# A change to a kernel

A Trainium2 kernel in raw Bass. Each change is traced through the code before it is run; then its result is given, and at the end why.

## The inputs

From the reference program:

~~~python
kernel_name = 'mk_xattn_seq_d2_seqx_r4_306c3e'
~~~

The reference program's inputs, by name, type and shape:

~~~text
x: float32 [128, 128, 256]
ctx_1024: float32 [128, 128, 256]
L0_xattn_ln1_g: float32 [256]
L0_xattn_ln1_b: float32 [256]
L0_xattn_sa_wq: float32 [256, 256]
L0_xattn_sa_bq: float32 [256]
L0_xattn_sa_wk: float32 [256, 256]
L0_xattn_sa_bk: float32 [256]
L0_xattn_sa_wv: float32 [256, 256]
L0_xattn_sa_bv: float32 [256]
L0_xattn_sa_wo: float32 [256, 256]
L0_xattn_sa_bo: float32 [256]
L0_xattn_ln2_g: float32 [256]
L0_xattn_ln2_b: float32 [256]
L0_xattn_ca_wq: float32 [256, 256]
L0_xattn_ca_bq: float32 [256]
L0_xattn_ca_wk: float32 [256, 256]
L0_xattn_ca_bk: float32 [256]
L0_xattn_ca_wv: float32 [256, 256]
L0_xattn_ca_bv: float32 [256]
L0_xattn_ca_wo: float32 [256, 256]
L0_xattn_ca_bo: float32 [256]
L0_xattn_ln3_g: float32 [256]
L0_xattn_ln3_b: float32 [256]
L0_xattn_fc1_w: float32 [256, 1024]
L0_xattn_fc1_b: float32 [1024]
L0_xattn_fc2_w: float32 [1024, 256]
L0_xattn_fc2_b: float32 [256]
L1_xattn_trans_W: float32 [512, 256]
L1_xattn_trans_b: float32 [256]
~~~

## The kernel

This version passes the check below. Parts that the changes do not touch are left out, as marked.

~~~python
from contextlib import ExitStack
import numpy as np
import concourse.bass as bass
from concourse import mybir
F32 = mybir.dt.float32
F32R = mybir.dt.float32r
BF16 = mybir.dt.bfloat16
ALU = mybir.AluOpType
ACT = mybir.ActivationFunctionType
AX_X = mybir.AxisListType.X
P = 128
TILES = 128
E = 256
KC = E // P
H = 16
HD = E // H
FF = 1024
FC = FF // P
G = 4
M = 2
FP = FC // 2
U = 4
# ... lines 23 to 25 left out
def build(nc, d, out_d):
    ctx = ExitStack()
    with ctx:
        def sb(name, shape, dt=F32):
            return ctx.enter_context(nc.sbuf_tensor(name, shape, dt))
# ... lines 31 to 43 left out
        ones_r = sb("ones_r", [P, P], F32R)
        wshapes = {"sqk": (KC, 2 * E), "sv": (KC, E), "so": (KC, E), "ckv": (KC, 2 * E), "cq": (KC, E),
                   "co": (KC, E), "f1": (KC, FF), "f2": (FC, E), "t1": (KC, E), "t2": (KC, E)}
        w_hi = {k: sb(f"w_{k}_hi", [P, *v], F32R) for k, v in wshapes.items()}
        w_lo = {k: sb(f"w_{k}_lo", [P, *v], F32R) for k, v in wshapes.items()}
# ... lines 49 to 54 left out
        bias_cq = sb("bias_cq", [P, E])
        bias_co = sb("bias_co", [P, E])
        bias_f2 = sb("bias_f2", [P, E])
        bias_t = sb("bias_t", [P, E])
        bias_f1 = sb("bias_f1", [P, FC])
# ... lines 60 to 67 stand in the diff
        vaug = {"s": [sb("vaug_s", [P, H, 2 * HD])] * 2,
                "c": [sb(f"vaug_c{i}", [P, H, 2 * HD]) for i in range(2)]}
        kct_hi = sb("kct_hi", [P, G, P], F32R)
        kct_lo = sb("kct_lo", [P, G, P], F32R)
        skt_hi = sb("skt_hi", [P, G, P], F32R)
        skt_lo = sb("skt_lo", [P, G, P], F32R)
        tqk = sb("tqk", [P, 2 * E])
        qkf = sb("qkf", [P, 2 * E])
        tkc = sb("tkc", [P, E])
        kcf = sb("kcf", [P, E])
        tqc = sb("tqc", [P, E])
        qcf = sb("qcf", [P, E])
        rsin = sb("rsin", [P, 2 * E])
        kd = sb("kd", [P, H, 2, HD])
        kcd = sb("kcd", [P, H, 2, HD])
        x2t_hi = sb("x2t_hi", [P, KC, P], F32R)
        x2t_lo = sb("x2t_lo", [P, KC, P], F32R)
        h3t_hi = sb("h3t_hi", [P, KC, M * P], F32R)
        h3t_lo = sb("h3t_lo", [P, KC, M * P], F32R)
        hid = [sb(f"hid{i}", [P, 2, M * P]) for i in range(2)]
        hid_hi = sb("hid_hi", [P, FC, M * P], F32R)
        hid_lo = sb("hid_lo", [P, FC, M * P], F32R)
        x3 = sb("x3", [P, E])
        x3t_hi = sb("x3t_hi", [P, KC, P], F32R)
        x3t_lo = sb("x3t_lo", [P, KC, P], F32R)
# ... lines 93 to 96 left out
        fatt = fexp
        fatt_t = sb("fatt_t", [P, P])
# ... lines 99 to 105 stand in the diff
        stage = [pt["s"][:, :, :, :].rearrange("p b g q -> p (b g q)"), rows_in[:, :, :].rearrange("p r n -> p (r n)")]
        ln_brep = x2b_all[:, 0:3 * KC * P].rearrange("p (l k n) -> p l k n", l=3, k=KC)
        osb = dict.fromkeys("sc", sb("osb", [P, G, P]))
        rinv = {c: sb(f"rinv_{c}", [P, H]) for c in "sc"}
        att = dict.fromkeys("sc", sb("att", [P, H, HD]))
# ... lines 111 to 117 stand in the diff
        bst = [sb(f"bst{n}", [P, 6]) for n in range(3)]
        bmv = [sb(f"bmv{n}", [P, 2]) for n in range(3)]
# ... lines 120 to 126 stand in the diff
        st_scaled, st_split, st_cst, st_bmm, st_setup = sem("st_scaled"), sem("st_split"), sem("st_cst"), sem("st_bmm"), sem("st_setup")
        st_ones = sem("st_ones")
        st_hi, st_badd = sem("st_hi"), sem("st_badd")
# ... lines 130 to 136 stand in the diff
                 "fatt", "trfa", "fatt_t", "fy", "fpre", "ftan", "fout", "x2b")
        s = {n: sem("s_" + n) for n in names}
        per_chain = ("qs_hi", "qs_lo", "trq", "qt", "sc", "nm", "trm", "mdiag", "sct", "exp", "pv", "osb", "tro",
                     "rinv", "att", "tra", "at_hi", "at_lo", "y", "x", "xres")
        sc_ = {c: {n: sem(f"s_{c}_{n}") for n in per_chain} for c in "sc"}
        ln_s = [{n: sem(f"s_ln{k}_{n}") for n in ("st", "mv", "var", "rstd", "xhat")} for k in range(3)]
        BIAS_BANKS = [A0, A1, B0, C0, sc[:, 0, :]]
        F1_BANKS = [C0, B0, A0, A1]
# ... lines 145 to 148 left out
        def n(at, k=1):
            return U * at[0] + at[1] + k
        def need(eng, sm, count):
            if not isinstance(count, int) or count > 0:
                eng.wait_ge(sm, count)
# ... lines 154 to 187 left out
        def _(sp):
# ... lines 189 to 227 left out
            def slot(i, u):
                load((i, u + 3))
                f = tiles(i, u)[2]
                if live(f):
                    sp.wait_ge(s["fout"], n(f))
                    sp.dma_start(tile_of(out_d, f[0] * U + f[1]), o_out[f[1] % 2][:, :]).then_inc(st_o[f[1] % 2], 16)
# ... lines 234 to 240 left out
        def _(pe):
            pe.wait_ge(st_cst, 1)
            for m, j in enumerate(LN_JOBS):
                pe.wait_ge(ld_w[j % 2], 16 * (j // 2 + 1))
                raw, ln = wview(j)[0], wjobs[j][2]
                if wjobs[j][0] == "f1":
                    for c in range(FC):
                        for k in range(KC):
                            mm = pe.matmul(BIAS_BANKS[m][:, c:c + 1], raw[:, k, c * P:(c + 1) * P], ln_b[:, ln, k:k + 1],
                                           start=(k == 0), stop=(k == KC - 1))
                else:
                    for k in range(KC):
                        mm = pe.matmul(BIAS_BANKS[m][:, 0:E], ln_brep[:, ln, k, :], raw[:, k, :],
                                       start=(k == 0), stop=(k == KC - 1))
                mm.then_inc(st_bmm, 1)
# ... lines 256 to 260 left out
            def split3(out, a_hi, a_lo, b_hi, b_lo, k, first, last):
                pe.matmul(out, a_hi, b_hi, start=first, stop=False, skip_group_check=True)
                pe.matmul(out, a_hi, b_lo, start=False, stop=False, skip_group_check=True)
                return pe.matmul(out, a_lo, b_hi, start=False, stop=last, skip_group_check=True)
            def trx(at):
# ... lines 266 to 302 stand in the diff
                pe.wait_ge(sc_[c]["qs_hi"], n(at))
                pe.wait_ge(sc_[c]["qs_lo"], n(at))
                if c == "s":
                    pe.wait_ge(s["v_s"], n(at))
                    pe.wait_ge(s["cw"], n(at))
                flat = qs[c][:, :, :, :].rearrange("p h s e -> p (h s e)").bitcast(F32)
                transposes(bank_of[c]["q"], flat, G).then_inc(sc_[c]["trq"], 1)
            def trk(at):
                pe.wait_ge(s["kd"], n(at))
                pe.wait_ge(s["tkc"], n(at))
                pe.wait_ge(s["v_c"], n(at))
                transposes(A1, kd[:, :, :, :].rearrange("p h s e -> p (h s e)"), G).then_inc(s["trk"], 1)
            def trkc(at):
                pe.wait_ge(s["kcd"], n(at))
                pe.wait_ge(sc_["s"]["qt"], n(at))
                transposes(A0, kcd[:, :, :, :].rearrange("p h s e -> p (h s e)"), G).then_inc(s["trkc"], 1)
            def keys_of(c, at):
                return (skt_hi, skt_lo) if c == "s" else (kct_hi, kct_lo)
            def causal_mask(mask):
                for b in range(G):
                    pe.matmul(sc[:, b, :].rearrange("p (g k) -> p g k", g=G), ident_bf[:, :],
                              mask[:, :].unsqueeze(1).broadcast_to([P, G, P]), start=True, stop=False,
                              skip_group_check=True)
            def scores(c, at):
                kh = keys_of(c, at)[0]
                pe.wait_ge(sc_[c]["qt"], n(at))
                pe.wait_ge(s["skt_hi" if c == "s" else "kct_hi"], n(at))
                if c == "s":
                    need(pe, sc_["c"]["exp"], G * n(at, 0))
                else:
                    pe.wait_ge(sc_["s"]["exp"], G * n(at))
                if c == "s":
# ... lines 335 to 344 stand in the diff
                    pe.wait_ge(s["skt_hi"], n(at))
                    pe.wait_ge(s["skt_lo"], n(at))
                else:
                    pe.wait_ge(sc_["c"]["qt"], n(at))
                pe.transpose(bank_of[c]["m"][:, 0:P], nm[c][:, :, :].rearrange("p b g -> p (b g)").bitcast(F32),
                             ident[:, :]).then_inc(sc_[c]["trm"], 1)
            def scores_t(c, at):
                kh, kl = keys_of(c, at)
                pe.wait_ge(sc_[c]["mdiag"], n(at))
# ... lines 354 to 385 stand in the diff
                transposes(bank_of[c]["a"], att[c][:, :, :].rearrange("p h e -> p (h e)"), KC)\
                    .then_inc(sc_[c]["tra"], 1)
            def y(c, at):
                pe.wait_ge(sc_[c]["at_hi"], n(at))
                pe.wait_ge(sc_[c]["at_lo"], n(at))
                w = "so" if c == "s" else "co"
                for k in range(KC):
                    mm = split3(bank_of[c]["y"][:, 0:E], at_hi[c][:, k, :], at_lo[c][:, k, :], w_hi[w][:, k, :],
                                w_lo[w][:, k, :], k, k == 0, k == KC - 1)
# ... lines 395 to 404 stand in the diff
                pe.wait_ge(s["x2t_lo"], n(at))
                for k in range(KC):
                    mm = split3(B0[:, 0:E], x2t_hi[:, k, :], x2t_lo[:, k, :], w_hi["cq"][:, k, :],
                                w_lo["cq"][:, k, :], k, k == 0, k == KC - 1)
                mm.then_inc(s["qc"], 1)
            def trx3(at):
                pe.wait_ge(ln_s[2]["xhat"], n(at))
                transposes(B0, xhat[2][:, :], KC).then_inc(s["trx3"], 1)
            def f1(i, u):
                gd, k, f = group(i, u), (i, u - 1), (i, u - FUSE_LAG)
                if gd is None:
                    return
                pe.wait_ge(s["h3t_hi"], n(k))
# ... lines 418 to 426 stand in the diff
                                    w_lo["f1"][:, kk, c * P:(c + 1) * P], h3t_hi[:, kk, :], h3t_lo[:, kk, :],
                                    kk, kk == 0, kk == KC - 1)
                    if c % 2:
                        mm.then_inc(s["f1"], 1)
            def f2(at):
                j = at[1] % M
                gd = 2 * at[0] + at[1] // M + 1
                pe.wait_ge(s["hid_hi"], FP * gd)
                pe.wait_ge(s["hid_lo"], FP * gd)
                need(pe, s["fpre"], n(at, 0))
                for c in range(FC):
                    mm = split3(C0[:, 0:E], hid_hi[:, c, j * P:(j + 1) * P], hid_lo[:, c, j * P:(j + 1) * P],
                                w_hi["f2"][:, c, :], w_lo["f2"][:, c, :], c, c == 0, c == FC - 1)
                mm.then_inc(s["f2"], 1)
            def trf(at):
                pe.wait_ge(s["x3"], n(at))
                transposes(C0, x3[:, :], KC).then_inc(s["trf"], 1)
# ... lines 444 to 452 stand in the diff
                pe.wait_ge(s["fatt"], n(at))
                pe.transpose(C0[:, 0:P], fatt[:, :], ident[:, :]).then_inc(s["trfa"], 1)
            def fy(at):
                pe.wait_ge(s["fatt_t"], n(at))
                pe.wait_ge(s["cw"], n(at))
                pe.matmul(C0[:, 0:E], fatt_t[:, :], cw[at[1] % U][:, :], start=True, stop=False, skip_group_check=True)
                for k in range(KC):
                    mm = split3(C0[:, 0:E], x3t_hi[:, k, :], x3t_lo[:, k, :], w_hi["t1"][:, k, :],
                                w_lo["t1"][:, k, :], k, False, k == KC - 1)
                mm.then_inc(s["fy"], 1)
            def slot(i, u):
# ... lines 464 to 504 stand in the diff
                dve.memset(v[:, :, HD:2 * HD], 1.0)
            dve.memset(mhalf[:, :], -0.5)
# ... lines 507 to 513 left out
            dve.tensor_copy(ones_r[:, :], ones_f[:, :].broadcast_to([P, P]))
# ... lines 515 to 547 left out
            def ln1(at):
                if not live(at):
                    return
                dve.wait_ge(ld_x[at[1] % U], lds(at))
                need(dve, s["trx"], n(at, 0))
                layernorm(0, x_in[at[1] % U], at)
# ... lines 554 to 560 stand in the diff
                nh = width // HD
                for half in range(2):
                    w = dve.tensor_tensor(o[:, :, half, :], v[:, :, 1 - half, :],
                                          rope_s[:, half * 8:half * 8 + 8].unsqueeze(1).broadcast_to([P, nh, 8]),
                                          ALU.mult)
                w.then_inc(sig, 1)
            def bias_add(at, out, bank, bias, ready, signal):
                dve.wait_ge(ready, n(at))
                dve.tensor_tensor(out, bank, bias, ALU.add).then_inc(signal, 1)
            def rope(at, t, out, width, sig_t, sig_a, sig_b, sig_o, rsin_used, count):
                dve.wait_ge(sig_t, n(at))
                need(dve, rsin_used, count)
                rotate(rsin[:, 0:width], t[:, :], sig_b, width)
                dve.wait_ge(sig_b, n(at))
                dve.wait_ge(sig_a, n(at))
                dve.tensor_tensor(out[:, :], out[:, :], rsin[:, 0:width], ALU.add).then_inc(sig_o, 1)
            def v_s(at):
                need(dve, sc_["s"]["pv"], n(at, 0))
                dve.wait_ge(s["vcw"], n(at))
                dve.tensor_tensor(vaug["s"][at[1] % 2][:, :, 0:HD], A0[:, 0:E].rearrange("p (h e) -> p h e", e=HD),
                                  bias_sv[:, :].rearrange("p (h e) -> p h e", e=HD), ALU.add).then_inc(s["v_s"], 1)
            def v_c(at):
                need(dve, sc_["c"]["pv"], n(at, -1))
                dve.wait_ge(s["kvc"], n(at))
                dve.tensor_tensor(vaug["c"][at[1] % 2][:, :, 0:HD], A1[:, E:2 * E].rearrange("p (h e) -> p h e", e=HD),
                                  bias_ckv[:, E:2 * E].rearrange("p (h e) -> p h e", e=HD), ALU.add)\
                    .then_inc(s["v_c"], 1)
            def qs_lo(c, at):
                dve.wait_ge(sc_[c]["qs_hi"], n(at))
                src = (qkf[:, 0:E] if c == "s" else qcf[:, :]).rearrange("p (h e) -> p h e", e=HD)
                sub(qs[c][:, :, 1, :], src, qs[c][:, :, 0, :], sc_[c]["qs_lo"])
            def skt_lo_(at):
                dve.wait_ge(s["skt_hi"], n(at))
                sub(skt_lo[:, :, :], A1[:, :].rearrange("p (k q) -> p k q", q=P), skt_hi[:, :, :], s["skt_lo"])
            def kct_lo_(at):
# ... lines 596 to 604 stand in the diff
                                  dmask[:, :].unsqueeze(2).broadcast_to([P, G, P]), ALU.mult)\
                    .then_inc(sc_[c]["mdiag"], 1)
            def normalise(c, at):
                bank = bank_of[c]["o"][:, :].rearrange("p (h s) -> p h s", s=2 * HD)
                dve.wait_ge(sc_[c]["tro"], n(at))
                dve.reciprocal(rinv[c][:, :], bank[:, :, HD]).then_inc(sc_[c]["rinv"], 1)
                dve.wait_ge(sc_[c]["rinv"], n(at))
                dve.tensor_tensor(att[c][:, :, :], bank[:, :, 0:HD],
                                  rinv[c][:, :].unsqueeze(2).broadcast_to([P, H, HD]), ALU.mult)\
                    .then_inc(sc_[c]["att"], 1)
            def at_lo_(c, at):
                dve.wait_ge(sc_[c]["at_hi"], n(at))
                sub(at_lo[c][:, :, :], bank_of[c]["a"][:, 0:E].rearrange("p (k q) -> p k q", k=KC), at_hi[c][:, :, :],
                    sc_[c]["at_lo"])
            def residual(c, at):
                dst = x1 if c == "s" else x2
                dve.wait_ge(sc_[c]["xres"], n(at))
# ... lines 622 to 628 left out
            def x2t_lo_(at):
                dve.wait_ge(s["x2t_hi"], n(at))
                sub(x2t_lo[:, :, :], B0[:, 0:E].rearrange("p (k q) -> p k q", k=KC), x2t_hi[:, :, :], s["x2t_lo"])
            def h3t_lo_(at):
                j = at[1] % M
                dve.wait_ge(s["h3t_hi"], n(at))
# ... lines 635 to 643 left out
            def x3_(at):
                dve.wait_ge(s["f2"], n(at))
                dve.wait_ge(s["x2b"], n(at))
                need(dve, s["fout"], n(at, 0))
                dve.tensor_tensor(x3[:, :], C0[:, 0:E], x2b[at[1] % U][:, :], ALU.add).then_inc(s["x3"], 1)
            def x3t_lo_(at):
                dve.wait_ge(s["x3t_hi"], n(at))
                sub(x3t_lo[:, :, :], C0[:, 0:E].rearrange("p (k q) -> p k q", k=KC), x3t_hi[:, :, :], s["x3t_lo"])
            def fmax_(at):
                dve.wait_ge(s["fs"], n(at))
                dve.tensor_reduce(fmax[:, :], C0[:, 0:P], AX_X, ALU.max, negate=True).then_inc(s["fmax"], 1)
            def fatt_(at):
                dve.wait_ge(s["fexp"], n(at))
                dve.reciprocal(frec[:, :], fsum[:, :]).then_inc(s["frec"], 1)
                dve.wait_ge(s["frec"], n(at))
                dve.tensor_scalar(fatt[:, :], fexp[:, :], frec[:, 0:1], None, ALU.mult).then_inc(s["fatt"], 1)
            def fpre_(at):
                dve.wait_ge(s["fy"], n(at))
                need(dve, s["fout"], n(at, 0))
                dve.tensor_tensor(fpre[:, :], C0[:, 0:E], bias_t[:, :], ALU.add).then_inc(s["fpre"], 1)
            def slot(i, u):
# ... lines 665 to 700 stand in the diff
        @block.scalar
        def _(act):
            act.wait_ge(st_setup, 1)
            def copy(out, src, signal):
                act.copy(out, src).then_inc(signal, 1)
            def xc_hi(at):
# ... lines 707 to 713 stand in the diff
                src = (qkf[:, 0:E] if c == "s" else qcf[:, :]).rearrange("p (h e) -> p h e", e=HD)
                copy(qs[c][:, :, 0, :], src, sc_[c]["qs_hi"])
            def twice(dst, src, at, ready, used, signal):
                act.wait_ge(ready, n(at))
                need(act, used, n(at, 0))
                v = src.rearrange("p (h e) -> p h e", e=HD).unsqueeze(2).broadcast_to([P, H, 2, HD])
# ... lines 720 to 747 stand in the diff
                copy(osb[c][:, :, :].rearrange("p g q -> p (g q)"), bank_of[c]["pv"][:, :], sc_[c]["osb"])
            def at_hi_(c, at):
                act.wait_ge(sc_[c]["tra"], n(at))
                copy(at_hi[c][:, :, :], bank_of[c]["a"][:, 0:E].rearrange("p (k q) -> p k q", k=KC), sc_[c]["at_hi"])
            def x2t_hi_(at):
                act.wait_ge(s["trx2"], n(at))
                copy(x2t_hi[:, :, :], B0[:, 0:E].rearrange("p (k q) -> p k q", k=KC), s["x2t_hi"])
            def h3t_hi_(at):
                j = at[1] % M
                act.wait_ge(s["trx3"], n(at))
                if j == 0:
                    need(act, s["f1"], FP * (2 * at[0] + at[1] // M))
                copy(h3t_hi[:, :, j * P:(j + 1) * P], B0[:, 0:E].rearrange("p (k q) -> p k q", k=KC), s["h3t_hi"])
            def gelus(i, u):
# ... lines 762 to 764 left out
                for c in range(FC):
# ... lines 766 to 768 left out
                    act.activation(hid[c // 2 % 2][:, c % 2, :], F1_BANKS[c // 2][:, c % 2 * M * P:(c % 2 + 1) * M * P],
                                   ACT.Gelu_apprx_tanh, bias=bias_f1[:, c:c + 1]).then_inc(s["gelu"], 1)
            def x3t_hi_(at):
                act.wait_ge(s["trf"], n(at))
                copy(x3t_hi[:, :, :], C0[:, 0:E].rearrange("p (k q) -> p k q", k=KC), s["x3t_hi"])
            def fexp_(at):
                act.wait_ge(s["fmax"], n(at))
                act.activation(fexp[:, :], C0[:, 0:P], ACT.Exp, bias=fmax[:, 0:1], accum_out=fsum[:, :])\
                   .then_inc(s["fexp"], 1)
            def fatt_t_(at):
                act.wait_ge(s["trfa"], n(at))
                copy(fatt_t[:, :], C0[:, 0:P], s["fatt_t"])
            def ftan_(at):
                act.wait_ge(s["fpre"], n(at))
                act.activation(fpre[:, :], fpre[:, :], ACT.Tanh).then_inc(s["ftan"], 1)
            def slot(i, u):
# ... lines 785 to 811 stand in the diff
        def _(pool):
            pool.wait_ge(st_setup, 1)
            def cosines(at, out, t, width, ready, signal, used, used2):
                pool.wait_ge(ready, n(at))
                need(pool, used, n(at, 0))
                if used2:
                    need(pool, used2, n(at, 0))
# ... lines 819 to 822 left out
            def rstd_(k, at):
                if not live(at):
                    return
                q = ln_s[k]
                pool.wait_ge(q["mv"], n(at))
                pool.tensor_tensor(rstd[k][:, :], bmv[k][:, 1:2], eps_t[:, :], ALU.add).then_inc(q["var"], 1)
                pool.wait_ge(q["var"], n(at))
                pool.tensor_tensor(rstd[k][:, :], rstd[k][:, :], mhalf[:, :], ALU.pow).then_inc(q["rstd"], 1)
            def xres_s(at):
# ... lines 832 to 838 stand in the diff
                pool.wait_ge(sc_["s"]["x"], n(at))
                need(pool, sc_["c"]["x"], n(at, 0))
                pool.tensor_tensor(xres["c"][at[1] % 2][:, :], x1[:, :], bias_co[:, :], ALU.add)\
                    .then_inc(sc_["c"]["xres"], 1)
            def x2b_(at):
                pool.wait_ge(sc_["c"]["x"], n(at))
                need(pool, s["x3"], n(at, -3))
                pool.tensor_tensor(x2b[at[1] % U][:, :], x2[:, :], bias_f2[:, :], ALU.add).then_inc(s["x2b"], 1)
            def hid_hi_(i, u):
                gd = group(i, u)
                if gd is None:
                    return
                need(pool, s["f2"], n((i, u - FUSE_LAG)))
                for c in range(FP):
                    pool.wait_ge(s["gelu"], FC * (gd - 1) + 2 * c + 2)
                    pool.tensor_tensor(hid_hi[:, 2 * c:2 * c + 2, :], hid[c % 2][:, :, :],
                                       ones_f[:, :].unsqueeze(1).broadcast_to([P, 2, M * P]), ALU.mult).then_inc(s["hid_hi"], 1)
            def fout_(at):
                pool.wait_ge(s["ftan"], n(at))
                need(pool, st_o[at[1] % 2], 16 * (2 * at[0] + at[1] // 2))
                pool.tensor_tensor(o_out[at[1] % 2][:, :], fpre[:, :], x3[:, :], ALU.add).then_inc(s["fout"], 1)
            def slot(i, u):
# ... lines 861 to 875 stand in the diff
            steps(pool, slot)
def shape_constants():
# ... lines 878 to 901 left out
~~~

## The check

Each version is built for the chip and then run in the instruction-level simulator with its race detector on. The run must end, and the outputs must be finite and agree with the reference within bounds. A version can fail by a data race, a semaphore race, a deadlock, NaN or inf, wrong values, a read of memory that it has not written, or a refusal by the build. The simulator fills memory that was never written with NaN and refuses most reads of bytes that still belong to an earlier tile. The race detector takes semaphore waits and drains, with what follows from them, as order. Queue order serves between TensorE's matmuls and transposes, except in the row-tile case below; on another engine it does not order a compute instruction's write after an earlier compute instruction's read, whatever the distance. It also counts as data races, when nothing orders them, two engines on one PSUM bank and 32-partition quadrant, reads included; two matmuls from different row tiles of one tiling mode into one bank and quadrant; and two Pool instructions in which different Q7 cores both read or both write the same 16 partitions, the cores being counted from each operand's start partition. A wait on an engine's compute instruction covers its earlier compute instructions. Most reads of SBUF or PSUM bytes last written under another tensor's name are refused, padding included.

## Change 1, to the kernel above

~~~diff
--- before.py
+++ after.py
@@ -60,8 +60,10 @@
         rows_in = sb("rows_in", [P, 2 * U, E])
         x_in = [rows_in[:, i, :] for i in range(U)]
         c_in = [rows_in[:, U + i, :] for i in range(U)]
-        xct_hi = [sb(f"xct_hi{i}", [P, 2 * KC, P], F32R) for i in range(U)]
-        xct_lo = [sb(f"xct_lo{i}", [P, 2 * KC, P], F32R) for i in range(U)]
+        xt_hi = sb("xt_hi", [P, KC, P], F32R)
+        xt_lo = sb("xt_lo", [P, KC, P], F32R)
+        ct_hi = [sb(f"ct_hi{i}", [P, KC, P], F32R) for i in range(U)]
+        ct_lo = [sb(f"ct_lo{i}", [P, KC, P], F32R) for i in range(U)]
         cw = [sb(f"cw{i}", [P, E]) for i in range(U)]
         x2b_all = sb("x2b_all", [P, U * E])
         x2b = [x2b_all[:, i * E:(i + 1) * E] for i in range(U)]
@@ -99,7 +101,7 @@
         fpre = sb("fpre", [P, E])
         o_out = [sb(f"o_out{i}", [P, E]) for i in range(2)]
         qs = {c: sb(f"qs_{c}", [P, H, 2, HD], F32R) for c in "sc"}
-        qt = {c: sb(f"qt_{c}", [P, G, P], F32R) for c in "sc"}
+        qt = dict.fromkeys("sc", sb("qt", [P, G, G, P], F32R))
         nm = {c: sb(f"nm_{c}", [P, G, 32], F32R) for c in "sc"}
         mdiag = dict.fromkeys("sc", sb("mdiag", [P, G, P], F32R))
         pt = dict.fromkeys("sc", sb("pt", [P, G, G, P]))
@@ -111,7 +113,7 @@
         at_hi = dict.fromkeys("sc", sb("at_hi", [P, KC, P], F32R))
         at_lo = dict.fromkeys("sc", sb("at_lo", [P, KC, P], F32R))
         mask_f, mask_tf = osb["s"][:, 0, :], osb["s"][:, 1, :]
-        xres = {c: [sb(f"xres_{c}", [P, E])] * 2 for c in "sc"}
+        xres = {"s": [sb(f"xres_s{i}", [P, E]) for i in range(2)], "c": [sb("xres_c", [P, E])] * 2}
         x1 = sb("x1", [P, E])
         x2 = sb("x2", [P, E])
         xhat = [sb("xhat0", [P, E])] + [sb("xhat1", [P, E])] * 2
@@ -120,7 +122,7 @@
         rstd = [sb(f"rstd{n}", [P, 1]) for n in range(3)]
         sc = ctx.enter_context(nc.psum_tensor("sc", [P, G, 512], F32))
         A0, A1, B0, C0 = [ctx.enter_context(nc.psum_tensor(n, [P, 512], F32)) for n in ("A0", "A1", "B0", "C0")]
-        bank_of = {"s": {"q": A0, "m": A1, "pv": A0, "o": A1, "a": A0, "y": A1},
+        bank_of = {"s": {"q": A0, "m": A1, "pv": B0, "o": B0, "a": B0, "y": B0},
                    "c": {"q": B0, "m": B0, "pv": B0, "o": B0, "a": B0, "y": B0}}
         ld_w = [sem(f"ld_w{i}") for i in range(2)]
         ld_cst = sem("ld_cst")
@@ -130,7 +132,7 @@
         ld_x = [sem(f"ld_x{i}") for i in range(G)]
         ld_c = [sem(f"ld_c{i}") for i in range(G)]
         st_o = [sem(f"st_o{i}") for i in range(2)]
-        names = ("trx", "xc_hi", "xc_lo", "qk", "kvc", "vcw", "tqk", "r1", "r2", "qkf", "tkc", "r1k", "r2k", "kcf",
+        names = ("trx", "xt_hi", "xt_lo", "xc_hi", "xc_lo", "qk", "kvc", "vcw", "tqk", "r1", "r2", "qkf", "tkc", "r1k", "r2k", "kcf",
                  "v_s", "v_c", "cw", "kd", "kcd", "trk", "skt_hi", "skt_lo", "trkc", "kct_hi", "kct_lo",
                  "trx2", "x2t_hi", "x2t_lo", "qc", "tqc", "r1q", "r2q", "qcf", "trx3", "h3t_hi", "h3t_lo",
                  "f1", "gelu", "hid_hi", "hid_lo", "f2", "x3", "trf", "x3t_hi", "x3t_lo", "fs", "fmax", "fexp", "frec",
@@ -266,37 +268,39 @@
                 u = at[1]
                 pe.wait_ge(ln_s[0]["xhat"], n(at))
                 pe.wait_ge(ld_c[u % U], lds(at))
-                need(pe, sc_["s"]["at_hi"], n(at, 0))
-                need(pe, sc_["s"]["at_lo"], n(at, 0))
+                need(pe, s["kct_hi"], n(at, 0))
+                need(pe, s["kct_lo"], n(at, 0))
                 if u % M == 1:
                     need(pe, s["gelu"], FC * before(*at))
                 transposes(A0[:, 0:E], xhat[0][:, :], KC)
                 transposes(A0[:, E:2 * E], c_in[u % U], KC).then_inc(s["trx"], 1)
             def qk(at):
                 u = at[1]
-                pe.wait_ge(s["xc_hi"], n(at))
-                pe.wait_ge(s["xc_lo"], n(at))
-                need(pe, sc_["s"]["x"], n(at, 0))
+                pe.wait_ge(s["xt_hi"], n(at))
+                pe.wait_ge(s["xt_lo"], n(at))
+                need(pe, sc_["s"]["mdiag"], n(at, 0))
                 if u % M == 1:
                     need(pe, s["gelu"], FC * before(*at))
                 for k in range(KC):
-                    mm = split3(A1[:, :], xct_hi[u % U][:, k, :], xct_lo[u % U][:, k, :], w_hi["sqk"][:, k, :],
+                    mm = split3(A1[:, :], xt_hi[:, k, :], xt_lo[:, k, :], w_hi["sqk"][:, k, :],
                                 w_lo["sqk"][:, k, :], k, k == 0, k == KC - 1)
                 mm.then_inc(s["qk"], 1)
             def vcw(at):
-                xh, xl = xct_hi[at[1] % U], xct_lo[at[1] % U]
+                ch, cl = ct_hi[at[1] % U], ct_lo[at[1] % U]
+                pe.wait_ge(s["xc_hi"], n(at))
+                pe.wait_ge(s["xc_lo"], n(at))
                 for k in range(KC):
-                    split3(A0[:, 0:E], xh[:, k, :], xl[:, k, :], w_hi["sv"][:, k, :], w_lo["sv"][:, k, :],
+                    split3(A0[:, 0:E], xt_hi[:, k, :], xt_lo[:, k, :], w_hi["sv"][:, k, :], w_lo["sv"][:, k, :],
                            k, k == 0, False)
                 for k in range(KC):
-                    mm = split3(A0[:, E:2 * E], xh[:, KC + k, :], xl[:, KC + k, :], w_hi["t2"][:, k, :],
+                    mm = split3(A0[:, E:2 * E], ch[:, k, :], cl[:, k, :], w_hi["t2"][:, k, :],
                                 w_lo["t2"][:, k, :], k, False, k == KC - 1)
                 mm.then_inc(s["vcw"], 1)
             def kvc(at):
-                xh, xl = xct_hi[at[1] % U], xct_lo[at[1] % U]
+                ch, cl = ct_hi[at[1] % U], ct_lo[at[1] % U]
                 pe.wait_ge(s["tqk"], n(at))
                 for k in range(KC):
-                    mm = split3(A1[:, :], xh[:, KC + k, :], xl[:, KC + k, :], w_hi["ckv"][:, k, :],
+                    mm = split3(A1[:, :], ch[:, k, :], cl[:, k, :], w_hi["ckv"][:, k, :],
                                 w_lo["ckv"][:, k, :], k, k == 0, k == KC - 1)
                 mm.then_inc(s["kvc"], 1)
             def trq(c, at):
@@ -335,10 +339,9 @@
                     causal_mask(mask_bf)
                 for g in range(G):
                     for b in range(G):
-                        mm = pe.matmul(sc[:, b, g * P:(g + 1) * P], qt[c][32 * b:32 * b + 32, g, :],
-                                       kh[32 * b:32 * b + 32, g, :], start=(g == 0 and c == "c"), stop=(g == G - 1),
-                                       skip_group_check=True)
-                mm.then_inc(sc_[c]["sc"], 1)
+                        mm = pe.matmul(sc[:, g, b * P:(b + 1) * P], qt[c][:, g, b, :], kh[:, g, :],
+                                       start=(b == 0 and c == "c"), stop=(b == G - 1), skip_group_check=True)
+                    mm.then_inc(sc_[c]["sc"], 1)
             def trm(c, at):
                 pe.wait_ge(sc_[c]["nm"], n(at))
                 if c == "s":
@@ -354,32 +357,31 @@
                 pe.wait_ge(s["skt_lo" if c == "s" else "kct_lo"], n(at))
                 if c == "s":
                     causal_mask(mask_t_bf)
-                for b in range(G):
-                    pe.matmul(sc[:, b, :], ones_r[32 * b:32 * b + 32, :],
-                              mdiag[c][32 * b:32 * b + 32, :, :].rearrange("p g q -> p (g q)"), start=(c == "c"), stop=False, skip_group_check=True)
+                for g in range(G):
+                    pe.matmul(sc[:, g, :], ones_r[32 * g:32 * g + 32, :],
+                              mdiag[c][32 * g:32 * g + 32, :, :].rearrange("p b q -> p (b q)"), start=(c == "c"),
+                              stop=False, skip_group_check=True)
                 for g in range(G):
                     for kk in (kh, kl):
-                        for b in range(G):
-                            mm = pe.matmul(sc[:, b, g * P:(g + 1) * P], kk[32 * b:32 * b + 32, g, :],
-                                           qt[c][32 * b:32 * b + 32, g, :], start=False,
-                                           stop=(g == G - 1 and kk is kl), skip_group_check=True)
-                mm.then_inc(sc_[c]["sct"], 1)
+                        mm = pe.matmul(sc[:, g, :], kk[:, g, :], qt[c][:, g, :, :].rearrange("p b q -> p (b q)"),
+                                       start=False, stop=(kk is kl), skip_group_check=True)
+                    mm.then_inc(sc_[c]["sct"], 1)
             def pv(c, at):
                 if c == "s":
-                    pe.wait_ge(s["kct_hi"], n(at))
-                    pe.wait_ge(s["kct_lo"], n(at))
-                pe.wait_ge(sc_[c]["exp"], G * n(at))
+                    need(pe, s["h3t_hi"], n(at, 0))
+                    need(pe, s["h3t_lo"], n(at, 0))
+                    if at[1] % M == 0:
+                        need(pe, s["gelu"], FC * (2 * at[0] + at[1] // M))
                 pe.wait_ge(s["v_s" if c == "s" else "v_c"], n(at))
                 for g in range(G):
+                    pe.wait_ge(sc_[c]["exp"], G * n(at, 0) + g + 1)
                     for b in range(G):
                         mm = pe.matmul(bank_of[c]["pv"][32 * b:32 * b + 32, g * P:(g + 1) * P],
-                                       vaug[c][at[1] % 2][:, G * g + b, :], pt[c][:, b, g, :], start=True, stop=True,
+                                       vaug[c][at[1] % 2][:, G * g + b, :], pt[c][:, g, b, :], start=True, stop=True,
                                        skip_group_check=True)
                 mm.then_inc(sc_[c]["pv"], 1)
             def tro(c, at):
                 pe.wait_ge(sc_[c]["osb"], n(at))
-                if c == "s":
-                    pe.wait_ge(sc_["s"]["mdiag"], n(at))
                 transposes(bank_of[c]["o"], osb[c][:, :, :].rearrange("p g q -> p (g q)"), G).then_inc(sc_[c]["tro"], 1)
             def tra(c, at):
                 pe.wait_ge(sc_[c]["att"], n(at))
@@ -395,10 +397,6 @@
                 mm.then_inc(sc_[c]["y"], 1)
             def trx2(at):
                 pe.wait_ge(ln_s[1]["xhat"], n(at))
-                need(pe, s["h3t_hi"], n(at, 0))
-                need(pe, s["h3t_lo"], n(at, 0))
-                if at[1] % M == 0:
-                    need(pe, s["gelu"], FC * (2 * at[0] + at[1] // M))
                 transposes(B0, xhat[1][:, :], KC).then_inc(s["trx2"], 1)
             def qc(at):
                 pe.wait_ge(s["x2t_hi"], n(at))
@@ -418,9 +416,9 @@
                 pe.wait_ge(s["h3t_lo"], n(k))
                 need(pe, s["fpre"], n(f))
                 if live((i, u)):
-                    pe.wait_ge(sc_["s"]["at_hi"], n((i, u)))
-                    pe.wait_ge(sc_["s"]["at_lo"], n((i, u)))
-                    pe.wait_ge(sc_["s"]["x"], n((i, u)))
+                    pe.wait_ge(s["kct_hi"], n((i, u)))
+                    pe.wait_ge(s["kct_lo"], n((i, u)))
+                    pe.wait_ge(sc_["s"]["mdiag"], n((i, u)))
                 for c in range(FC):
                     for kk in range(KC):
                         mm = split3(F1_BANKS[c // 2][:, c % 2 * M * P:(c % 2 + 1) * M * P], w_hi["f1"][:, kk, c * P:(c + 1) * P],
@@ -444,9 +442,9 @@
             def fs(at):
                 pe.wait_ge(s["x3t_hi"], n(at))
                 pe.wait_ge(s["x3t_lo"], n(at))
-                xh, xl = xct_hi[at[1] % U], xct_lo[at[1] % U]
+                ch, cl = ct_hi[at[1] % U], ct_lo[at[1] % U]
                 for k in range(KC):
-                    mm = split3(C0[:, 0:P], x3t_hi[:, k, :], x3t_lo[:, k, :], xh[:, KC + k, :], xl[:, KC + k, :],
+                    mm = split3(C0[:, 0:P], x3t_hi[:, k, :], x3t_lo[:, k, :], ch[:, k, :], cl[:, k, :],
                                 k, k == 0, k == KC - 1)
                 mm.then_inc(s["fs"], 1)
             def trfa(at):
@@ -464,41 +462,42 @@
                 a, k, f = tiles(i, u)
                 A, K, F = live(a), live(k), live(f)
                 if A: trx(a)
+                if K: pv("s", k)
+                if A: qk(a)
+                if K: tro("s", k)
+                if A: vcw(a)
+                if K: tra("s", k)
+                if A: kvc(a)
+                if K: y("s", k)
+                if F: f2(f)
                 if K: trx2(k)
-                if F: f2(f)
-                if A: qk(a)
+                if F: trf(f)
                 if K: qc(k)
-                if A: vcw(a)
-                if F: trf(f)
+                if A: trk(a)
+                if F: fs(f)
                 if K: trq("c", k)
                 if K: scores("c", k)
-                if A: kvc(a)
-                if F: fs(f)
+                if F: trfa(f)
+                if F: fy(f)
+                if A: trq("s", a)
                 if K: trm("c", k)
-                if A: trq("s", a)
                 if K: scores_t("c", k)
-                if A: trk(a)
                 if A: trkc(a)
-                if F: trfa(f)
+                if K: pv("c", k)
                 if A: scores("s", a)
-                if K: pv("c", k)
                 if K: tro("c", k)
+                if K: tra("c", k)
                 if A: trm("s", a)
-                if F: fy(f)
-                if K: tra("c", k)
+                if K: y("c", k)
                 if A: scores_t("s", a)
-                if K: y("c", k)
-                if A: pv("s", a)
-                if A: tro("s", a)
                 if K: trx3(k)
-                if A: tra("s", a)
-                if A: y("s", a)
                 f1(i, u)
             steps(pe, slot)
         @block.vector
         def _(dve):
             def sub(out, a, hi, signal):
                 dve.tensor_tensor(out, a, hi.bitcast(F32), ALU.subtract).then_inc(signal, 1)
+            dve.memset(qt["s"][:, :, :, :].bitcast(F32), 0.0)
             dve.memset(nm["s"][:, :, :].bitcast(F32), 0.0)
             dve.memset(nm["c"][:, :, :].bitcast(F32), 0.0)
             for v in (vaug["s"][0], *vaug["c"]):
@@ -554,7 +553,11 @@
             def xc_lo(at):
                 u = at[1]
                 dve.wait_ge(s["xc_hi"], n(at))
-                sub(xct_lo[u % U][:, :, :], A0[:, :].rearrange("p (k q) -> p k q", q=P), xct_hi[u % U][:, :, :], s["xc_lo"])
+                need(dve, s["fs"], n(at, -3))
+                need(dve, s["vcw"], n(at, 0))
+                sub(xt_lo[:, :, :], A0[:, 0:E].rearrange("p (k q) -> p k q", q=P), xt_hi[:, :, :], s["xt_lo"])
+                sub(ct_lo[u % U][:, :, :], A0[:, E:2 * E].rearrange("p (k q) -> p k q", q=P), ct_hi[u % U][:, :, :],
+                    s["xc_lo"])
             def rotate(out2, src, sig, width):
                 v = src.rearrange("p (h s e) -> p h s e", s=2, e=HD // 2)
                 o = out2.rearrange("p (h s e) -> p h s e", s=2, e=HD // 2)
@@ -596,9 +599,11 @@
                 dve.wait_ge(s["kct_hi"], n(at))
                 sub(kct_lo[:, :, :], A0[:, :].rearrange("p (k q) -> p k q", q=P), kct_hi[:, :, :], s["kct_lo"])
             def maxima(c, at):
-                dve.wait_ge(sc_[c]["sc"], n(at))
-                dve.tensor_reduce(nm[c][:, :, 0:G], sc[:, :, :].rearrange("p b (g k) -> p b g k", g=G), AX_X, ALU.max,
-                                  negate=True).then_inc(sc_[c]["nm"], 1)
+                for half in (slice(0, 2), slice(2, 4)):
+                    dve.wait_ge(sc_[c]["sc"], G * n(at, 0) + half.stop)
+                    w = dve.tensor_reduce(nm[c][:, half, 0:G], sc[:, half, :].rearrange("p g (b k) -> p g b k", b=G),
+                                          AX_X, ALU.max, negate=True)
+                w.then_inc(sc_[c]["nm"], 1)
             def mdiag_(c, at):
                 dve.wait_ge(sc_[c]["trm"], n(at))
                 dve.tensor_tensor(mdiag[c][:, :, :], bank_of[c]["m"][:, 0:P].unsqueeze(1).broadcast_to([P, G, P]),
@@ -665,36 +670,36 @@
                 a, k, f = tiles(i, u)
                 A, K, F = live(a), live(k), live(f)
                 if A: xc_lo(a)
-                if K: x2t_lo_(k)
-                if F: x3_(f)
                 if A: bias_add(a, tqk[:, :], A1[:, :], bias_sqk[:, :], s["qk"], s["tqk"])
-                if K: bias_add(k, tqc[:, :], B0[:, 0:E], bias_cq[:, :], s["qc"], s["tqc"])
-                if K: rope(k, tqc, qcf, E, s["tqc"], s["r1q"], s["r2q"], s["qcf"], s["kcf"], n(k))
-                if A: rope(a, tqk, qkf, 2 * E, s["tqk"], s["r1"], s["r2"], s["qkf"], s["qcf"], n(a, 0))
-                if K: qs_lo("c", k)
+                if K: normalise("s", k)
+                if A: rope(a, tqk, qkf, 2 * E, s["tqk"], s["r1"], s["r2"], s["qkf"], s["qcf"], n(a, -1))
                 if A: v_s(a)
-                if F: x3t_lo_(f)
-                if K: maxima("c", k)
+                if K: at_lo_("s", k)
                 if A: qs_lo("s", a)
                 if A: bias_add(a, tkc[:, :], A1[:, 0:E], bias_ckv[:, 0:E], s["kvc"], s["tkc"])
+                if K: residual("s", k)
                 if A: v_c(a)
+                if A: rope(a, tkc, kcf, E, s["tkc"], s["r1k"], s["r2k"], s["kcf"], s["qkf"], n(a))
+                if F: x3_(f)
+                if K: x2t_lo_(k)
+                if K: bias_add(k, tqc[:, :], B0[:, 0:E], bias_cq[:, :], s["qc"], s["tqc"])
+                if K: rope(k, tqc, qcf, E, s["tqc"], s["r1q"], s["r2q"], s["qcf"], s["kcf"], n(a) if A else n(k))
+                if K: qs_lo("c", k)
+                if A: skt_lo_(a)
+                if F: x3t_lo_(f)
                 if F: fmax_(f)
+                if K: maxima("c", k)
+                if F: fatt_(f)
                 if K: mdiag_("c", k)
-                if A: rope(a, tkc, kcf, E, s["tkc"], s["r1k"], s["r2k"], s["kcf"], s["qkf"], n(a))
-                if A: skt_lo_(a)
+                if F: fpre_(f)
                 if A: kct_lo_(a)
-                if F: fatt_(f)
                 if A: maxima("s", a)
                 if K: normalise("c", k)
+                if K: at_lo_("c", k)
                 if A: mdiag_("s", a)
-                if K: at_lo_("c", k)
-                if F: fpre_(f)
                 if K: residual("c", k)
                 ln1((i, u + 1))
                 if K: h3t_lo_(k)
-                if A: normalise("s", a)
-                if A: at_lo_("s", a)
-                if A: residual("s", a)
                 hid_lo_(i, u)
             ln1((0, 0))
             steps(dve, slot)
@@ -707,7 +712,9 @@
                 u = at[1]
                 need(act, s["fs"], n(at, -3))
                 act.wait_ge(s["trx"], n(at))
-                copy(xct_hi[u % U][:, :, :], A0[:, :].rearrange("p (k q) -> p k q", q=P), s["xc_hi"])
+                need(act, s["vcw"], n(at, 0))
+                copy(xt_hi[:, :, :], A0[:, 0:E].rearrange("p (k q) -> p k q", q=P), s["xt_hi"])
+                copy(ct_hi[u % U][:, :, :], A0[:, E:2 * E].rearrange("p (k q) -> p k q", q=P), s["xc_hi"])
             def qs_hi(c, at):
                 act.wait_ge(s["qkf" if c == "s" else "qcf"], n(at))
                 need(act, sc_[c]["trq"], n(at, 0))
@@ -720,28 +727,34 @@
                 copy(dst[:, :, :, :], v, signal)
             def qt_(c, at):
                 act.wait_ge(sc_[c]["trq"], n(at))
-                need(act, sc_[c]["sct"], n(at, 0))
-                copy(qt[c][:, :, :], bank_of[c]["q"][:, :].rearrange("p (k q) -> p k q", q=P), sc_[c]["qt"])
+                if c == "s":
+                    need(act, sc_["c"]["sct"], G * n(at, 0))
+                else:
+                    act.wait_ge(sc_["s"]["sct"], G * n(at))
+                for b in range(G):
+                    part = slice(32 * b, 32 * b + 32)
+                    w = act.copy(qt[c][part, :, b, :], bank_of[c]["q"][part, :].rearrange("p (g q) -> p g q", q=P))
+                w.then_inc(sc_[c]["qt"], 1)
             def skt_hi_(at):
                 act.wait_ge(s["trk"], n(at))
-                need(act, sc_["s"]["sct"], n(at, 0))
+                need(act, sc_["s"]["sct"], G * n(at, 0))
                 copy(skt_hi[:, :, :], A1[:, :].rearrange("p (k q) -> p k q", q=P), s["skt_hi"])
             def kct_hi_(at):
                 act.wait_ge(s["trkc"], n(at))
-                need(act, sc_["c"]["sct"], n(at, 0))
+                need(act, sc_["c"]["sct"], G * n(at, 0))
                 copy(kct_hi[:, :, :], A0[:, :].rearrange("p (k q) -> p k q", q=P), s["kct_hi"])
             def cw_(at):
                 act.wait_ge(s["v_s"], n(at))
                 need(act, s["fy"], n(at, -3))
                 copy(cw[at[1] % U][:, :], A0[:, E:2 * E], s["cw"])
             def exps(c, at):
-                act.wait_ge(sc_[c]["sct"], n(at))
                 if c == "s":
                     need(act, sc_["c"]["pv"], n(at, 0))
                 else:
                     need(act, sc_["s"]["pv"], n(at))
-                for b in range(G):
-                    act.activation(pt[c][:, b, :, :].rearrange("p g q -> p (g q)"), sc[:, b, :], ACT.Exp)\
+                for g in range(G):
+                    act.wait_ge(sc_[c]["sct"], G * n(at, 0) + g + 1)
+                    act.activation(pt[c][:, g, :, :].rearrange("p b q -> p (b q)"), sc[:, g, :], ACT.Exp)\
                        .then_inc(sc_[c]["exp"], 1)
             def osb_(c, at):
                 act.wait_ge(sc_[c]["pv"], n(at))
@@ -785,27 +798,27 @@
                 a, k, f = tiles(i, u)
                 A, K, F = live(a), live(k), live(f)
                 if A: xc_hi(a)
-                if K: x2t_hi_(k)
-                if K: qs_hi("c", k)
-                if A: cw_(a)
-                if F: x3t_hi_(f)
-                if K: qt_("c", k)
+                if K: osb_("s", k)
                 if A: qs_hi("s", a)
                 if A: twice(kd, qkf[:, E:2 * E], a, s["qkf"], s["trk"], s["kd"])
+                if A: cw_(a)
+                if K: at_hi_("s", k)
+                if A: twice(kcd, kcf[:, :], a, s["kcf"], s["trkc"], s["kcd"])
+                if K: x2t_hi_(k)
+                if F: x3t_hi_(f)
+                if A: skt_hi_(a)
+                if K: qs_hi("c", k)
+                if K: qt_("c", k)
                 if F: fexp_(f)
+                if F: fatt_t_(f)
+                if K: exps("c", k)
                 if A: qt_("s", a)
-                if A: twice(kcd, kcf[:, :], a, s["kcf"], s["trkc"], s["kcd"])
-                if A: skt_hi_(a)
                 if A: kct_hi_(a)
-                if K: exps("c", k)
-                if F: fatt_t_(f)
                 if K: osb_("c", k)
                 if K: at_hi_("c", k)
                 if F: ftan_(f)
                 if A: exps("s", a)
-                if A: osb_("s", a)
                 if K: h3t_hi_(k)
-                if A: at_hi_("s", a)
                 gelus(i, u)
             steps(act, slot)
         @block.gpsimd
@@ -832,7 +845,7 @@
                 if not live(at):
                     return
                 pool.wait_ge(ld_x[at[1] % U], lds(at))
-                need(pool, sc_["s"]["x"], n(at, 0))
+                need(pool, sc_["s"]["x"], n(at, -1))
                 pool.tensor_tensor(xres["s"][at[1] % 2][:, :], x_in[at[1] % U], bias_so[:, :], ALU.add)\
                     .then_inc(sc_["s"]["xres"], 1)
             def xres_c(at):
@@ -861,15 +874,15 @@
                 a, k, f = tiles(i, u)
                 A, K, F = live(a), live(k), live(f)
                 if A: cosines(a, qkf, tqk, 2 * E, s["tqk"], s["r1"], sc_["s"]["qs_lo"], s["kd"])
+                if K: rstd_(1, k)
+                if K: xres_c(k)
+                if A: cosines(a, kcf, tkc, E, s["tkc"], s["r1k"], s["kcd"], None)
                 if K: cosines(k, qcf, tqc, E, s["tqc"], s["r1q"], sc_["c"]["qs_lo"], None)
-                if A: cosines(a, kcf, tkc, E, s["tkc"], s["r1k"], s["kcd"], None)
                 if F: fout_(f)
                 if K: rstd_(2, k)
+                if K: x2b_(k)
                 rstd_(0, (i, u + 1))
-                if K: x2b_(k)
                 xres_s((i, u + 1))
-                if A: rstd_(1, a)
-                if A: xres_c(a)
                 hid_hi_(i, u)
             rstd_(0, (0, 0))
             xres_s((0, 0))
~~~

### Trace

1. Diff, in order.
 - `xct_*` splits into single `xt_hi/xt_lo` and four-slot `ct_hi/ct_lo`.
 - `qt` becomes one shared `[P, G, G, P]` tile. `xres["s"]` gets two buffers.
 - The "s" chain's `pv/o/a/y` move to bank B0. New semaphores are `xt_hi` and `xt_lo`.
 - `trx`, `qk`, `vcw`, `kvc` and `fs` get new operands, new waits or both. `scores`, `scores_t` and `pv` now go bank by group g, and `sc`/`sct` count G per tile.
 - `trx2`'s B0 waits move to `pv("s")`; `f1`'s waits change.
 - The slot orders of PE, DVE, ACT and Pool change, with `pv("s")` to `residual("s")` delayed to k, the tile before a.
 - DVE gains a memset of `qt`; `maxima` is halved; `qt_` makes four quadrant copies; `exps` waits per g.

2. Space. `xct` was 4 × 2 × 2048 = 16384 bytes per partition. `xt` plus `ct` take 2048 + 8192 = 10240. `qt` goes from 4096 to 8192, and `xres` adds 1024. The net change is -1024 bytes, so there is no growth.

3. Does the head algebra still hold? Head h = 4g+b has its 32 transposed rows at partitions 32b of chunk g. `qt_` writes only `qt[part, :, b, :]`, so every other quadrant of `[:, g, b, :]` must be zero. `dve.memset(qt["s"]...bitcast(F32), 0.0)` supplies that, and copies never touch the off-diagonal blocks. Then `qt[:, g, b, :]` against `kh[:, g, :]` over K=128 gives head (g,b) at `sc[:, g, b*P:]`. `maxima` writes `nm[:, g, b]`; the transpose puts it at row 32g+b, and `ones_r[32*g:...]` sums rows 32g to 32g+31 with `dmask` choosing b. The result lands in bank g, column block b, matching `pt[:, g, b, :]` in `pv`. Values agree.

4. Is the memset ordered before ACT and PE use? It sits among setup memsets ahead of ACT's `act.wait_ge(st_setup, 1)`; the line that increments `st_setup` is left out. Zero is unchanged by rounding, and the copies write F32R. Whether the builder objects to bytes first written through an F32 view is something the Trainium skill does not say.

5. Row tiles. Old `scores` put row tile b in bank b. Now only `ones_r[32*g]` is a 32-row operand, and it touches bank g alone; the rest are K=128. No bank sees two row tiles of one mode. Moving size is 4 × 128 = 512 fp32, one bank, which the Trainium skill's PSUM page allows.

6. Can DVE or ACT read an `sc` bank while PE writes it? `maxima` half one waits `G*n(at,0)+2`, reading banks 0 and 1 while PE writes 2 and 3; half two waits for 4. For tile 5 these are 22 and 24. `exps` waits `20+g+1` and reads bank g, which gets no later `scores_t` write. `scores_t` starts only after `mdiag`, hence after both halves. `scores("s",a)` waits for all "c" exps of a-1; `scores("c",k)` waits for all "s" exps of k. Banks never meet.

7. B0 writers for k=5. `pv("s",5)` waits `h3t_hi/lo` ≥ 5, the readers of `trx3(4)`, and for even k the gelus, with the count formerly in `trx2`. `tro` waits `osb`, `tra` waits `att`, `y` waits both `at` halves. `trx2` waits `xhat1`, which follows the residual's read of y; the residual's bank operand is in left-out lines. `qc` waits both x2t parts, `trq("c")` waits qs after `tqc`, `trm` waits `qt`, and `pv("c")` follows `mdiag` through `sct`. `tro`/`tra`/`y` repeat, `trx3` follows `xhat2`, and `f1` waits h3t. Each is closed.

8. A0 and A1. A0: `trx` waits previous `kct_hi/lo`; `vcw` waits `xc_hi` and `xc_lo`, which cover the earlier xt copy and subtraction; `trq("s")` waits `v_s` and `cw`; `trkc` waits `qt`. A1: `qk` waits previous `mdiag`, the reader of `trm("s")`; `kvc` waits `tqk`; `trk` waits `tkc` and `v_c`; `trm` waits skt. `f1` waits exactly `kct_hi/lo` and `mdiag` of a. With no live a, `scores_t` has already waited for these of the last tile.

9. Shared SBUF tiles. `xt` is rewritten after `vcw` of the previous tile (`need(act, s["vcw"], n(at, 0))`, likewise DVE). `qt`: "s" waits `sct` "c" of a-1; "c" waits `sct` "s" of k. `osb("s",k)` waits `pv("s",k)`, which PE runs after `tro("c",k-1)`; TensorE order serves there. `att` and `at_*` close the same way through `tro` and `tra`. `pt` has mutual `pv` waits. `xhat[1]`: `residual("s",k)` follows `y("s",k)`, after `trx3(k-1)`. `vaug["s"]`: `v_s(a)` waits `pv` of k.

10. `rsin` was suspicious: `rope(a)` now waits `qcf` at `n(a, -1)`. In slot 1 that is 0, so no wait is emitted, although `kcf(0)` read `rsin` last. Is the new write ordered after that read? In slot 0 DVE runs `kct_lo_(0)`, waiting `kct_hi`, which follows `trkc`, `kcd` and ACT's wait on `kcf` ≥ 1. That chain orders it. In slot 6, `qcf` ≥ 5 names tile 4, DVE's last rope of slot 5. The "c" rope waits `kcf` of a, just before it.

11. `xres_s` for tile t waits `x` ≥ t-1, so tile t-2, the same buffer, is consumed; the residual's index is left out. `x1`: `residual("c",k)` waited on `xres_c(k)`, so the next `x1` write is ordered. `x2b_(k)` comes before `xres_c(k+1)` on Pool, and `residual("c")` waits for the latter.

12. Deadlock, a middle slot. PE reaches `tro("s")` after `pv`, `qk`; ACT's `osb` is right after `xc_hi`. DVE `normalise` then frees `tra`; `v_s` precedes `at_lo`, and ACT `cw_` precedes `at_hi`, so both proceed. `residual("s")` needs Pool `rstd_(1,k)`, behind only the tqk cosines. Then `v_c`, `kcf`, `x3_` run; `trx2` precedes `trf`; `qc`, `tqc`, `qcf`, with Pool's third cosines, free `trq("c")`. `trk` precedes it and needs only `kd`, `tkc`, `v_c`.

13. Second half. `scores("c")` precedes `trfa`; DVE `maxima("c")` precedes `fatt_`; ACT `fatt_t_` precedes `exps("c")`; PE `fy` precedes `trm("c")`. Then `exps("c")`, `qt("s")`, `trkc`, `kct_hi`, `osb("c")`, `scores("s")`, `maxima("s")`, `normalise("c")`, `tra("c")`, `trm("s")`, `y("c")` chain forward. Pool `fout_` needs `ftan`, which follows `fpre` and `at_hi("c")`, both before `residual("c")` needs `rstd_(2)`. No cycle appears. First and last slots only drop blocks.

14. Weighing: no printed line yields a fault. The riskiest new access is the `rsin` rewrite in slot 1, closed by `dve.wait_ge(s["kct_hi"], n(at))` through ACT's wait on `kcf`. Remaining doubt lies in left-out load, residual and setup lines and in the F32-view memset of an F32R operand. The forecast is a pass.

Verdict before the run: it passes the check (chance of passing: 82 in 100).

### Result

The version passed the check.

## Why change 1 passed

A near version deadlocked:

~~~text
DeadlockException: Deadlock detected!
simulate(): machine quiescent with 13 timeline(s) still parked — deadlock:
  Core 0: ACT waits for PE, PE waits for ACT.
  The program has branches, so an instruction said to be still to come may never run.
  Core 0: ACT is stuck at I-5800 (EventSemaphore, just before kernel.py:710): s_trk (Sem142) is 1 and must be >= 2. PE I-461 (Matmult, kernel.py:261) would add 1, but comes 11 instructions after I-448, where PE is stuck; 10 more instructions would add to it.
[cut]
~~~

From that version to this one:

~~~diff
--- before.py
+++ after.py
@@ -805,7 +805,7 @@
                 if K: at_hi_("s", k)
                 if A: twice(kcd, kcf[:, :], a, s["kcf"], s["trkc"], s["kcd"])
-                if A: skt_hi_(a)
                 if K: x2t_hi_(k)
                 if F: x3t_hi_(f)
+                if A: skt_hi_(a)
                 if K: qs_hi("c", k)
                 if K: qt_("c", k)
~~~

One place where this schedule can break is the order of ACT's blocks against PE's in the first half of a slot. PE's slot runs `if K: qc(k)` before `if A: trk(a)`, and `qc` starts with `pe.wait_ge(s["x2t_hi"], n(at))`. ACT produces `x2t_hi` in `x2t_hi_(k)`, while `skt_hi_(a)` blocks on `act.wait_ge(s["trk"], n(at))`.

The passing order, `if K: x2t_hi_(k)` and `if F: x3t_hi_(f)` before `if A: skt_hi_(a)`, lets `qc` run, so PE reaches `trk`. The earlier `x3t_hi_` adds no cycle, because PE issues `trf` before `qc`.

The near version puts `skt_hi_(a)` ahead of `x2t_hi_(k)`. Its message says ACT is stuck because `s_trk` is 1 and must be at least 2, that is at tile 1 with k at tile 0. PE I-461 would add 1, but comes 11 instructions after I-448, where PE is stuck waiting for ACT. I-448 is likely the `x2t_hi` wait in `qc`; the message does not name PE's semaphore.

The deciding rule is that a queue blocked on a wait issues nothing behind it. It follows from the code and the message.

On a chip. No chip run of this version is shown, and a pass in the simulator leaves that open.

The trace in hindsight. Steps 12 and 13 decided it, by walking the slot forward without finding a cycle. Step 12 placed `trx2`, `qc` and `trk` on PE, yet never named the ACT edge, `x2t_hi_` before `skt_hi_`, on which the near version hangs; the closure was therefore partial.

Recounted: the space change of -1024 bytes, the waits 22 and 24 for tile 5, and `qcf` ≥ 5 in slot 6 all hold.

The pass settles, for the simulator, step 4's doubts about the position of the `qt` memset and its F32 view. Steps 4, 7 and 11 rested partly on left-out setup and residual lines.

To carry over. When blocks are reordered on several in-order queues, check for each wait on one engine that everything ahead of its producer on the other engine can finish without a block still behind that wait.
